# A change to a kernel

A Trainium2 kernel in raw Bass. Each change is traced through the code before it is run; then its result is given, and at the end why.

## The inputs

From the reference program:

~~~python
kernel_name = 'mk_macaron_d1_jaxref_r8_90a7e0'
_drawn_inputs = setup_inputs
def setup_inputs(seed: int=0):
    np.random.seed(seed)
    _w = jnp.asarray
    def _L0_attn_setup():
        import jax, jax.numpy as jnp
        import numpy as np
        N_HEAD = 16
        EPS = 1e-05
        ROPE_BASE = 10000.0
        key = jax.random.key(seed)
        ks = jax.random.split(key, 6)
        B, T, C = (2, 256, 128)
        s = 0.02
        return {'x': jax.random.normal(ks[0], (B, T, C), dtype=jnp.float32), 'wq': jax.random.normal(ks[1], (C, C), dtype=jnp.float32) * s, 'wk': jax.random.normal(ks[2], (C, C), dtype=jnp.float32) * s, 'wv': jax.random.normal(ks[3], (C, C), dtype=jnp.float32) * s, 'wproj': jax.random.normal(ks[4], (C, C), dtype=jnp.float32) * s, 'g_rms': jnp.ones((C // N_HEAD,), dtype=jnp.float32)}
    _L0_attn_in = _L0_attn_setup()
    def _L0_ffn_setup():
        import jax, jax.numpy as jnp
        import numpy as np
        D_MODEL, D_FF, N_EXP = (128, 512, 8)
        key = jax.random.key(seed)
        ks = jax.random.split(key, 8)
        s = lambda fan_in: 1.0 / np.sqrt(fan_in)
        x = jax.random.normal(ks[0], (4, 256, D_MODEL), dtype=jnp.float32)
        Wr = jax.random.uniform(ks[1], (N_EXP, D_MODEL), jnp.float32, -s(D_MODEL), s(D_MODEL))
        br = jax.random.uniform(ks[2], (N_EXP,), jnp.float32, -s(D_MODEL), s(D_MODEL))
        W1 = jax.random.uniform(ks[3], (N_EXP, D_FF, D_MODEL), jnp.float32, -s(D_MODEL), s(D_MODEL))
        b1 = jax.random.uniform(ks[4], (N_EXP, D_FF), jnp.float32, -s(D_MODEL), s(D_MODEL))
        W2 = jax.random.uniform(ks[5], (N_EXP, D_MODEL, D_FF), jnp.float32, -s(D_FF), s(D_FF))
        b2 = jax.random.uniform(ks[6], (N_EXP, D_MODEL), jnp.float32, -s(D_FF), s(D_FF))
        return {'x': x, 'Wr': Wr, 'br': br, 'W1': W1, 'b1': b1, 'W2': W2, 'b2': b2}
    _L0_ffn_in = _L0_ffn_setup()
    _d = {'L0_attn_x': _L0_attn_in['x'], 'L0_attn_wq': _L0_attn_in['wq'], 'L0_attn_wk': _L0_attn_in['wk'], 'L0_attn_wv': _L0_attn_in['wv'], 'L0_attn_wproj': _L0_attn_in['wproj'], 'L0_attn_g_rms': _L0_attn_in['g_rms'], 'L0_ffn_Wr': _L0_ffn_in['Wr'], 'L0_ffn_br': _L0_ffn_in['br'], 'L0_ffn_W1': _L0_ffn_in['W1'], 'L0_ffn_b1': _L0_ffn_in['b1'], 'L0_ffn_W2': _L0_ffn_in['W2'], 'L0_ffn_b2': _L0_ffn_in['b2']}
    _x0 = _d['L0_attn_x']
    _d['L0_attn_x'] = jax.random.normal(jax.random.fold_in(jax.random.key(seed), 1), (16, 256, 128), dtype=_x0.dtype)
    del _x0
    return _d
def setup_inputs(seed=0):
    import zlib
    import numpy as np
    out = dict(_drawn_inputs(seed))
    spreads = {'L0_attn_g_rms': (1.0, 0.6)}
    factors = {'L0_attn_wq': 6.196, 'L0_attn_wk': 8.0, 'L0_attn_wv': 5.443, 'L0_attn_wproj': 5.307}
    for name, (base, spread) in spreads.items():
        noise = np.random.default_rng([zlib.crc32(name.encode()), seed]).standard_normal(out[name].shape)
        drawn = base * np.exp(spread * noise) if base else spread * noise
        out[name] = jnp.asarray(drawn.astype(out[name].dtype))
    for name, factor in factors.items():
        out[name] = (out[name] * factor).astype(out[name].dtype)
    return out
~~~

## The kernel

This version passes the check below. Parts that the changes do not touch are left out, as marked.

~~~python
import concourse.bass as bass
from concourse import mybir
from contextlib import ExitStack
import numpy as np
P = 128
SEQ_TILES = 2
N_SEQ = 16
N_TILES = N_SEQ * SEQ_TILES
T = SEQ_TILES * P
N_HEAD = 16
HD = P // N_HEAD
N_EXP = 8
# ... lines 13 to 15 left out
S_TILES = N_TILES + N_EXP - 1
# ... lines 17 to 21 left out
R_XS = 15
FIRST_XS = 7
R_WS = 3
R_YS = 6
# ... lines 26 to 53 left out
               32: (12,), 33: (13,), 34: (14,), 35: (15,)}
N_LOT = 1 + N_CHUNK
ROW = P + 3
ROW_STEP = P + 16
CAP = N_TILES * P + P
R_X2 = 15
ROUTE_LOTS = ((0, 12), (12, 20), (20, 26), (26, 32))
LAST_LOT = len(ROUTE_LOTS) - 1
POOL_NORM_AT = {32: 0, 45: 1}
POOL_LOGITS_AT = {35: 0, 48: 1}
# ... lines 64 to 72 stand in the diff
STORE_AT.update({n: (2 * n - 98, 2 * n - 97) for n in range(55, 59)})
STORE_AT.update({n: (2 * n - 100, 2 * n - 99) for n in range(60, 63)})
TABLE_AT = 60
# ... lines 76 to 81 stand in the diff
LAST = {"norm": 3, "inverse": 5, "logits": 5, "hot": 6, "seen": 7, "rank": 9, "place": 8,
        "ends": 9, "gaps": 10, "experts": 11, "offsets": 12}
XN_AT = {-20: 0, -16: 1, -10: 2, -8: 3, -2: 4}
GATHER_STEP = [0, 1, 2, 3, 4, 5, 6, 9, 10, 13, 14, 17, 18, 21, 22, 25]
def program(nc, x, wqkvT, wpT, g_rms, wrT, br, w1T, b1, w2T, b2,
            ident, before, ones, expert_rank, tile_start, rope_cos, rope_sin, out):
    F32, F32R, I32, BF16 = mybir.dt.float32, mybir.dt.float32r, mybir.dt.int32, mybir.dt.bfloat16
    ALU, ACT, AX = mybir.AluOpType, mybir.ActivationFunctionType, mybir.AxisListType.X
    ds = bass.ds
    rows = nc.dram_tensor("rows", [N_TILES * P, ROW_STEP], F32).ap()
    slots = nc.dram_tensor("slots", [N_EXP * CAP + P, ROW], F32).ap()
# ... lines 93 to 98 left out
    with ctx:
# ... lines 100 to 103 left out
        def sem(name):
            return ctx.enter_context(nc.semaphore(name))
# ... lines 106 to 108 left out
        Sent = sb("Sent", [P, ROW])
# ... lines 110 to 121 left out
        I = sb("I", [P, P])
# ... lines 123 to 186 left out
        Xs2 = AtCol[:].rearrange("p b d i -> p (b d i)").bitcast(F32)[:, 0:R_X2 * ROW].rearrange("p (u r) -> p u r", r=ROW)
        Xr = sb("Xr", [P, 2, P])
        Pt = sb("Pt", [P, 2, GH, SEQ_TILES, T])
        Xs = Pt[:].rearrange("p u h c t -> p (u h c t)")[:, 0:R_XS * ROW].rearrange("p (u x) -> p u x", x=ROW)
# ... lines 191 to 196 left out
        Ys = sb("Ys", [P, R_YS, P])
# ... lines 198 to 206 left out
        Zero = sb("Zero", [P, HD])
# ... lines 208 to 218 left out
        PS = pb("PS", [P, 8, 512])
# ... lines 220 to 227 left out
        lgT_ps = sem("lgT_ps")
# ... lines 229 to 247 left out
        x2_in = [sem(f"x2_in{u}") for u in range(R_X2)]
# ... lines 249 to 258 left out
        totals_ready = sem("totals_ready")
        after_ready = sem("after_ready")
        counts_ps = sem("counts_ps")
        slots_ready = sem("slots_ready")
        at_col = sem("at_col")
        at_tile = sem("at_tile")
        ids_ready = sem("ids_ready")
        tok_ps = sem("tok_ps")
        tok_ready = sem("tok_ready")
        rows_out = sem("rows_out")
        b1_ps = sem("b1_ps")
# ... lines 270 to 276 stand in the diff
        bs_ready = sem("bs_ready")
        xb_ready = sem("xb_ready")
        h_ps = sem("h_ps")
        hA_ready = sem("hA_ready")
        hB_ready = sem("hB_ready")
        y_ps = sem("y_ps")
# ... lines 283 to 289 stand in the diff
        xn_seq = sem("xn_seq")
        filled6 = sem("filled6")
        emptied6 = sem("emptied6")
        filled7 = sem("filled7")
        emptied7 = sem("emptied7")
        qkT_ps = sem("qkT_ps")
        qkT_ready = sem("qkT_ready")
        ss_sum = sem("ss_sum")
        ss_ready = sem("ss_ready")
        ln_ready = sem("ln_ready")
        rr_ready = sem("rr_ready")
# ... lines 301 to 311 left out
        const_done = sem("const_done")
        block = ctx.enter_context(nc.Block())
        N_ALL = N_SEQ * N_GRP
        N_CONST = 20
# ... lines 316 to 323 left out
        for j in range(GROUPS[1], N_TILES):
            GATHER_AT.setdefault(GATHER_STEP[j - GROUPS[1]], []).append(j)
# ... lines 326 to 378 left out
        def norm_seq(n, ahead=0):
            b = [b for b in range(N_SEQ) if n == N_GRP * b - (11 if b < 3 else 10) - ahead]
            return b[0] if b else -1
        def rank_bank(i):
            return bank_of("rank", i)
        def xt_bank(n):
            return n % 2 if n < SINGLE else 0
        def y_bank(n):
            return 6 + n % 2 if n < SINGLE else 1
        def tile_expert(k, t):
# ... lines 389 to 394 stand in the diff
            return TAIL_TILE <= n < S_TILES
        def count(first, n, u):
            return len([t for t in range(first, n + 1) if t % R_YS == u])
        @block.sync
        def _(sp):
            for dst, src in ((I, ident), (Wr, wrT)):
                sp.dma_start(dst[:], src).then_inc(turn_in, 16)
            for c in range(N_CHUNK):
                a, b = c * CH, (c + 1) * CH
                sp.dma_start(X[:, a:b, :], x_tiles[:, a:b, :]).then_inc(x_in[c], 16)
            for dst, src in ((Before, before), (Br, br.partition_broadcast(P)),
                             (Rank, expert_rank), (Start, tile_start.rearrange("a t -> (a t)").partition_broadcast(P))):
                sp.dma_start(dst[:], src).then_inc(route_in, 16)
            sp.dma_start(B1rows[:], b1.rearrange("(r p) -> r p", p=P)).then_inc(b1_in, 16)
            sp.dma_start(B2row, b2.unsqueeze(0)).then_inc(b2_in, 16)
            half = N_EXP * D_FF // 2
            sp.dma_start(W1[:, 0:half], w1T[:, 0:half]).then_inc(w1_in, 16)
            sp.wait_ge(const_done, N_CONST)
            sp.wait_ge(ln_shift, 1)
            for c in range(N_CHUNK):
                a, b = c * CH, (c + 1) * CH
                sp.dma_start(row_tiles[:, a:b, :], XX[:, a:b, :]).then_inc(rows_out, 16)
            sp.dma_start(W1[:, half:], w1T[:, half:]).then_inc(w1_in, 16)
            for a in (0, half):
                sp.dma_start(W2[:, a:a + half], w2T[:, a:a + half]).then_inc(w2_in, 16)
            def maxima_rows(b):
                sp.wait_ge(*emptied("nmaxT", b))
                for g in range(N_GRP):
                    sp.dma_start(QkT[SPLIT:P:32, (N_GRP * b + g) % R_QK, 0, :].bitcast(F32),
                                 NmaxT[g:P:32, b % 2, :].bitcast(F32)).then_inc(max_in[(N_GRP * b + g) % R_QK], 16)
            def late_loads():
                for dst, src in ((G8, g_rms.partition_broadcast(P)), (Cos, rope_cos), (Sin, rope_sin)):
                    sp.dma_start(dst[:], src).then_inc(rope_in, 16)
                sp.dma_start(Wqkv[:, 0:2 * P], wqkvT[:, 0:2 * P]).then_inc(rope_in, 16)
                sp.dma_start(Wqkv[:, 2 * P + N_EXP:3 * P + N_EXP], wqkvT[:, 2 * P:3 * P]).then_inc(rope_in, 16)
                for g in range(N_GRP):
                    for h in range(GH):
                        at = 2 * GH * HD * (g // 2) + 2 * HD * h + HD * (g % 2)
                        sp.dma_start(Wp[at:at + HD, 0:P], wpT[HD * (GH * g + h):HD * (GH * g + h + 1), :]).then_inc(wp_in, 16)
                sp.dma_start(slots[N_EXP * CAP:N_EXP * CAP + P, :], Sent[:]).then_inc(sent_out, 16)
            for s in range(S_TILES):
                sp.wait_ge(y_ready, s + 1)
                into = mid_first if s < SINGLE else mid_second if s < SECOND else mid
                sp.dma_start(into[s * P:(s + 1) * P, :], Ys[:, s % R_YS, :]).then_inc(y_kept[s % R_YS], 16)
                if s in COPY_TILE:
                    tiles, whole, more = ((SINGLE, mid_first, mid_second), (SECOND, mid_second, mid))[COPY_TILE[s]]
                    for u in range(R_YS):
                        sp.wait_ge(y_kept[u], 16 * count(0, tiles - 1, u))
                    if COPY_TILE[s]:
                        sp.wait_ge(copied, 16)
                    sp.dma_start(more[0:tiles * P, :], whole).then_inc(copied, 16)
                if s == NMAX_TILE:
                    maxima_rows(0)
                if s == LATE_LOADS:
                    late_loads()
# ... lines 450 to 458 stand in the diff
            for i in range(LAST_LOT):
                sp.wait_ge(lot_out[i], 16 * (ROUTE_LOTS[i][1] - ROUTE_LOTS[i][0]))
            for t in range(FULL):
                fetch_tile(t)
            sp.wait_ge(sent_ready, 1)
            for e in range(N_EXP):
                first = sp.value_load(SentI[0:1, e:e + 1], min_val=0, max_val=N_EXP * CAP - P)
                sp.dma_start(slots[ds(first, P), :], Sent[:]).then_inc(sent_out, 16)
            sp.wait_ge(offs_ready, 2)
            sp.wait_ge(sent_out, 16 * (N_EXP + 1))
# ... lines 469 to 476 stand in the diff
            nc.gpsimd.iota(Tile[:], [[1, S_TILES], [0, 2]], channel_multiplier=0, allow_small_or_imprecise_dtypes=True).then_inc(const_done, 1)
            nc.gpsimd.memset(XX[:, :, ROW:ROW_STEP], 0.0).then_inc(const_done, 1)
            nc.gpsimd.iota(FromEnd[:], [[P, N_TILES]], base=-N_TILES * P, channel_multiplier=0, allow_small_or_imprecise_dtypes=True).then_inc(const_done, 1)
            nc.gpsimd.iota(Row[:], [[0, 1]], channel_multiplier=1, allow_small_or_imprecise_dtypes=True).then_inc(const_done, 1)
            nc.gpsimd.memset(Smax[:], 0.0).then_inc(const_done, 1)
            nc.gpsimd.memset(HL[:, :, :, :, :, 3, :].rearrange("p u q t h d -> p (u q t h) d").bitcast(F32), 0.0).then_inc(const_done, 1)
            nc.gpsimd.memset(Vg[:], 0.0).then_inc(const_done, 1)
            nc.gpsimd.iota(Region[:], [[CAP, N_EXP]], channel_multiplier=0, allow_small_or_imprecise_dtypes=True).then_inc(const_done, 1)
            nc.gpsimd.iota(Id[:], [[P, N_TILES]], channel_multiplier=1).then_inc(const_done, 1)
            nc.gpsimd.memset(Sent[:], 0.0).then_inc(const_done, 1)
            pool.wait_ge(const_done, 11)
            nc.gpsimd.iota(Sent[:, P + 2:P + 3].bitcast(I32), [[0, 1]], base=N_TILES * P, channel_multiplier=0).then_inc(const_done, 1)
            nc.gpsimd.memset(Vg[:].rearrange("p u t k c -> p (u t k) c")[:, :, 0:GH * 32]
                             .rearrange("p n (h r) -> p n h r", r=32)[:, :, :, HD:HD + 1], 1.0).then_inc(const_done, 1)
            nc.gpsimd.memset(Zero[:], 0.0).then_inc(const_done, 1)
            nc.gpsimd.memset(HL[:, :, 1, :, :, 3, 0:1].rearrange("p u t h d -> p u (t h) d").bitcast(F32), 1.0).then_inc(const_done, 1)
            nc.gpsimd.memset(Ones[:], 1.0).then_inc(const_done, 1)
            nc.gpsimd.memset(Ranks32[:, 0, :], float(N_TILES)).then_inc(const_done, 1)
            nc.gpsimd.memset(Ranks32[:, 1, :], 0.0).then_inc(const_done, 1)
            nc.gpsimd.memset(Fresh[:], 1.0).then_inc(const_done, 1)
            pool.wait_ge(const_done, N_CONST - 1)
            nc.gpsimd.memset(Fresh[:, :, 0:1], 0.0).then_inc(const_done, 1)
            pool.wait_ge(const_done, N_CONST)
            pool.wait_ge(route_in, 16 * 4)
            pool.wait_ge(turn_in, 16 * 2)
            nc.gpsimd.tensor_scalar(NotBefore, Before[:], -1.0, 1.0, ALU.mult, ALU.add).then_inc(after_ready, 1)
            nc.gpsimd.tensor_copy(Ahead[:], Before[:]).then_inc(after_ready, 1)
            pool.wait_ge(after_ready, 1)
            nc.gpsimd.tensor_tensor(After, NotBefore, I[:], ALU.subtract).then_inc(after_ready, 1)
            def gather(t):
                u = t % R_XS
                if t >= R_XS:
                    pool.wait_ge(y_ready, t - R_XS + 1)
# ... lines 510 to 516 stand in the diff
            def place(i, j):
                if j == ROUTE_LOTS[i][0]:
                    pool.wait_ge(lot_ready, i + 1)
                pool.indirect_dma_start(
                    slots, bass.IndirectOffsetOnAxis(ap=SlotI[:, j:j + 1], axis=0),
                    XX[:, j, 0:ROW], None,
                    bounds_check=N_EXP * CAP - 1, oob_is_err=False).then_inc(lot_out[i], 16)
            def scatter(t):
                n = S_TILES + t
# ... lines 526 to 533 stand in the diff
                    X[:, j, :], None, whole,
                    bass.IndirectOffsetOnAxis(ap=SlotI[:, j:j + 1], axis=0),
                    bounds_check=tiles * P - 1, oob_is_err=False).then_inc(mid_in[lot(j)], 16)
            pool_norms = list(range(POOL_LOTS, N_LOT + 1)) + [N_LOT + 1 + i for i in (*POOL_NORM_AT.values(), LAST_LOT)]
            pool_logits = [*POOL_LOGITS_AT.values(), LAST_LOT]
            def lot_layernorm(i):
                r = LN[i]
                pt, ps = nc.gpsimd.tensor_tensor, nc.gpsimd.tensor_scalar
                done = 3 * pool_norms.index(i)
                if i <= N_LOT:
# ... lines 544 to 557 left out
            def rope(b, tt):
# ... lines 559 to 565 left out
                nc.gpsimd.tensor_tensor(Rot[:, u, :, tt, :].rearrange("p q (h d) -> p q h d", d=HD), heads,
                                        RopeA[:, tt].unsqueeze(2).to_broadcast([P, 2, N_HEAD, HD]), ALU.mult)
                half = HD // 2
                swapped = RotB[:, :, tt, :].rearrange("p q (h d) -> p q h d", d=HD)
                for a, c in ((0, half), (half, 0)):
                    last = nc.gpsimd.tensor_tensor(swapped[:, :, :, a:a + half], heads[:, :, :, c:c + half],
                                                   RopeB[:, tt, :, a:a + half].unsqueeze(2).to_broadcast([P, 2, N_HEAD, half]),
                                                   ALU.mult)
                last.then_inc(rot_terms, 1)
                if tt == 1:
                    j = SEQ_TILES * b
                    pool.wait_ge(std_ready, lot(j))
                    nc.gpsimd.tensor_tensor(Lg[:, j:j + SEQ_TILES, :], QkRaw[:, u, :, 2 * P:2 * P + N_EXP],
                                            Std[:, j:j + SEQ_TILES].unsqueeze(2).to_broadcast([P, SEQ_TILES, N_EXP]),
# ... lines 580 to 582 left out
            def split(b):
# ... lines 584 to 589 left out
                if b >= len(HIGH_TILE):
                    for qk, slots in HIGH:
                        hl = HL[:, u, qk].rearrange("p t h s d -> p (t h) s d")
                        last = nc.gpsimd.tensor_tensor(hl[:, :, slots, :],
                                                       Rn[:, u, n * qk:n * qk + n].unsqueeze(2).to_broadcast([P, n, 2, HD]),
                                                       Zero[:].unsqueeze(1).unsqueeze(1).to_broadcast([P, n, 2, HD]), ALU.add)
# ... lines 596 to 602 left out
            def lot_logits(i):
                r = slice(*ROUTE_LOTS[i])
                shape = [P, r.stop - r.start, N_EXP]
                pool.wait_ge(ln_rstd, N_LOT + 2 + i)
                nc.gpsimd.tensor_tensor(NegMr[:, r], Mean[:, r], Rstd[:, r], ALU.mult).then_inc(lg_terms, 1)
                pool.wait_ge(*emptied("proj", r.stop // SEQ_TILES - 1))
                nc.gpsimd.tensor_tensor(Lg[:, r], Lg[:, r], Rstd[:, r].unsqueeze(2).to_broadcast(shape), ALU.mult).then_inc(lg_terms, 1)
                pool.wait_ge(lg_terms, 2 * pool_logits.index(i) + 2)
                nc.gpsimd.tensor_scalar(NegMr[:, r], NegMr[:, r], -1.0, None, ALU.mult).then_inc(ln_shift, 1)
                nc.gpsimd.tensor_tensor(Lg[:, r], Lg[:, r], Br[:].unsqueeze(1).to_broadcast(shape), ALU.add).then_inc(lg_ready, 1)
            def step(n):
                if n in DRAIN_AT:
                    nc.gpsimd.drain()
                for k, j in enumerate(STORE_AT.get(n, ())):
                    pool.wait_ge(exp_ready, 2 * n + k)
# ... lines 618 to 623 stand in the diff
                    split(norm_seq(n))
                if seq(n, 14) >= 0:
                    rope(seq(n, 14), 1)
                for j in GATHER_AT.get(n, ()):
# ... lines 628 to 637 stand in the diff
            for t in range(FIRST_XS):
                gather(t)
            ahead = list(range(FIRST_XS, S_TILES))
            for t in range(S_TILES):
                pool.wait_ge(y_ready, t + 1)
                for _ in range(GATHERS.get(t, 1)):
                    if ahead:
                        gather(ahead.pop(0))
                for j in EARLY_LOADS.get(t, ()):
                    if j == 0:
                        stored(SINGLE)
                        pool.wait_ge(tables_ready, 1)
                    if j == GROUPS[0]:
                        stored(SECOND)
                        pool.wait_ge(copied, 16)
                    fetch(j)
                for n in RAMP_POOL.get(t, ()):
                    step(n)
            stored(S_TILES)
            pool.wait_ge(copied, 16 * 2)
            for n in range(RAMP_END, END):
# ... lines 659 to 673 stand in the diff
                pe.wait_ge(x_in[c], 16)
                if c >= len(TURN_BANKS):
                    pe.wait_ge(xnT_ready, c - len(TURN_BANKS) + 1)
                for u in range(CH):
                    last = nc.tensor.transpose(PS[:, TURN_BANKS[c % len(TURN_BANKS)], u * P:(u + 1) * P], X[:, CH * c + u, :], I[:])
                last.then_inc(xnT_ps, 1)
            def logits(r):
                pe.wait_ge(xnT_ready, CH * (r + 1))
                for i in range(CH):
                    last = nc.tensor.matmul(PS[32 * i:32 * i + 32, LGT_BANKS[r], :], Wr32[:], XT[:, CH * r + i, :],
                                            start=True, stop=True)
                last.then_inc(lgT_ps, 1)
# ... lines 686 to 720 left out
            def experts(k):
# ... lines 722 to 743 left out
                def down(t):
# ... lines 745 to 750 left out
                    if n >= SINGLE:
                        pe.wait_ge(y_ready, n)
                    elif n >= 2:
                        pe.wait_ge(y_ready, n - 1)
                    for c in range(FC):
                        last = nc.tensor.matmul(PS[:, y_bank(n), 0:P], HsT[:, n % 2, c, :],
# ... lines 757 to 760 left out
                for t in range(S_TILES + 1):
                    if k:
                        for n in DRAIN_FIRST.get(t, ()):
                            step(n)
                        if t == LAST["rank"]:
# ... lines 766 to 772 left out
                    if k:
                        for n in DRAIN_SECOND.get(t, ()):
# ... lines 775 to 779 left out
                    if not k:
# ... lines 781 to 784 left out
                        for n in RAMP_PE.get(t, ()):
                            step(n)
            def fill_const(count):
                for _ in range(count):
                    nc.tensor.matmul(PS[:, 7, :], Col[:, :, 0], Col[:].rearrange("p c i -> p (c i)").unsqueeze(1).to_broadcast([P, 2, 2 * P]),
# ... lines 790 to 889 left out
            def wp_turn():
                pe.wait_ge(wp_in, 16 * N_HEAD)
                pe.wait_ge(y_ready, SINGLE)
# ... lines 893 to 911 left out
            def step(n):
# ... lines 913 to 916 left out
                if n == 0:
                    pe.wait_ge(y_ready, S_TILES)
# ... lines 919 to 936 left out
            pe.wait_ge(const_done, 1)
# ... lines 938 to 969 left out
        def _(act):
            def copy(dst, src):
                return nc.scalar.activation(dst, src, ACT.Copy)
# ... lines 973 to 980 left out
            def chunk_copy(c):
                act.wait_ge(xnT_ps, c + 1)
                copy(XT[:, c, :], PS[:, TURN_BANKS[c % len(TURN_BANKS)], :]).then_inc(xnT_ready, 1)
            def logits_copy(r):
                act.wait_ge(lgT_ps, r + 1)
                copy(LgT[:, r, :], PS[:, LGT_BANKS[r], :]).then_inc(lgT_ready, 1)
            def ids():
                act.wait_ge(at_tile, 1)
                act.wait_ge(const_done, N_CONST)
                nc.scalar.activation(Ids[:, :, 1, :, :], AtTile[:], ACT.Copy, scale=Row[:, 0:1]).then_inc(ids_ready, 1)
            def experts(k):
                K0 = k * S_TILES
                def x_evacuate(t):
# ... lines 994 to 997 left out
                    copy(XsT[:, n % 2, :], PS[:, xt_bank(n), 0:P]).then_inc(xsT_ready, 1)
# ... lines 999 to 1008 left out
                def w_copy(t):
# ... lines 1010 to 1013 left out
                    copy(Ws[:, n % R_WS, :], W1[:, ds(e * D_FF, D_FF)]).then_inc(ws_ready, 1)
# ... lines 1015 to 1019 left out
                def run():
                    x_evacuate(0)
                    for t in range(S_TILES):
                        if k:
                            for n in DRAIN_FIRST.get(t, ()):
                                step(n)
                            if t == LAST["inverse"]:
# ... lines 1027 to 1034 left out
                        if k:
                            for n in DRAIN_SECOND.get(t, ()):
                                step(n)
                        else:
                            if t == WP_TURN:
                                act.wait_ge(wpT_ps, 1)
                                copy(WpT[:], PS[:, 7, 0:P]).then_inc(wpT_ready, 1)
                            if t in INVERSE_TILE:
                                inverse_deviation(INVERSE_TILE[t])
                            for n in RAMP_ACT.get(t, ()):
# ... lines 1045 to 1048 left out
            def exps(m, pair):
                if pair == 0:
                    act.wait_ge(score_ps, m + 1)
                    if m == 0:
                        act.wait_ge(y_ready, S_TILES)
# ... lines 1054 to 1056 left out
            def yu_copy(j):
# ... lines 1058 to 1061 left out
                copy(YuT[:, j % N_GRP, :], PS[:, 6, 0:T]).then_inc(emptied6, 1)
# ... lines 1063 to 1067 left out
            def turn_copy(n):
                b, c = seq(n, -7), seq(n, 17)
                act.wait_ge(*filled("turn", n))
                if b >= 0:
                    last = copy(YnT[:], PS[:, 7, 0:T])
                if c >= 0:
                    if c >= 2:
                        act.wait_ge(*filled("qkv1", c - 2))
                    last = copy(XnT[:, c % 2, 0:T], PS[:, 7, T:2 * T])
# ... lines 1077 to 1083 left out
            def qkv_copy(b, tt):
# ... lines 1085 to 1088 left out
                copy(QkRaw[:, b % 2, tt, :], PS[:, bank_of(f"qkv{tt}", b), 0:2 * P + N_EXP])
                copy(Vg[:, b % R_V, tt, :, 0:GH * 32].rearrange("p k (h r) -> p k h r", r=32)[:, :, :, 0:HD],
                     PS[:, bank_of(f"qkv{tt}", b), 2 * P + N_EXP:3 * P + N_EXP].rearrange("p (k h d) -> p k h d", k=N_GRP, d=HD)).then_inc(emptied(f"qkv{tt}", b)[0], 1)
            def qkT_copy(m):
# ... lines 1093 to 1095 left out
                copy(QkT[:, m % R_QK].rearrange("p q t -> p (q t)"), PS[:, qkT_bank(m), :]).then_inc(qkT_copied(m)[0], 1)
# ... lines 1097 to 1119 left out
            def high(b):
                u, n = b % 2, SEQ_TILES * N_HEAD
                act.wait_ge(rn_ready, b + 1)
                for qk, slots in HIGH:
                    hl = HL[:, u, qk].rearrange("p t h s d -> p (t h) s d")
                    last = copy(hl[:, :, slots, :], Rn[:, u, n * qk:n * qk + n].unsqueeze(2).to_broadcast([P, n, 2, HD]))
                last.then_inc(hi_ready, 1)
            def step(n):
# ... lines 1128 to 1147 left out
                if norm_seq(n, 1) >= 0:
                    inverse_root(norm_seq(n, 1))
# ... lines 1150 to 1156 left out
            for c in range(6):
                chunk_copy(c)
            logits_copy(0)
            for c in range(6, N_CHUNK):
                chunk_copy(c)
            logits_copy(1)
            inverse_deviation(0)
            act.wait_ge(b1_ps, 1)
            copy(B1T[:], PS[:, 4, 0:N_EXP * FC]).then_inc(b1_ready, 1)
            for i, bank in enumerate(B2_BANKS):
# ... lines 1167 to 1172 stand in the diff
            run()
            begin, run = experts(1)
            for n in range(RAMP_END, TAIL):
                step(n)
                if n == TAIL - 3:
                    begin()
            run()
        @block.vector
        def _(dve):
            def link(ins):
# ... lines 1183 to 1215 left out
            def scaled_logits(r, logits):
                shape = [P, r.stop - r.start, N_EXP]
                link(tt_(Lg[:, r], logits, Rstd[:, r].unsqueeze(2).to_broadcast(shape), ALU.mult))
                link(tt_(Lg[:, r], Lg[:, r], Br[:].unsqueeze(1).to_broadcast(shape), ALU.add))
            def one_hot(r):
                shape = [P, r.stop - r.start, N_EXP]
                over_experts = lambda a: a.unsqueeze(2).to_broadcast(shape)
                ranks = Rank[:].unsqueeze(1).to_broadcast(shape)
# ... lines 1224 to 1226 left out
            def pick(r):
                shape = [P, r.stop - r.start, N_EXP]
                over_experts = lambda a: a.unsqueeze(2).to_broadcast(shape)
                ranks = Rank[:].unsqueeze(1).to_broadcast(shape)
# ... lines 1231 to 1236 left out
            def slot_numbers(r, groups=()):
                shape = [P, r.stop - r.start, N_EXP]
                if groups:
                    a, b, c = groups
                    for k, (lo, hi) in enumerate(((0, a), (a, b), (b, c))):
                        last = tt_(Place[:, lo:hi], Seen[:, lo:hi], Bases[:, k].unsqueeze(1).to_broadcast([P, hi - lo, N_EXP]), ALU.add)
                    link(last)
                    past, far = [P, c - a, N_EXP], [P, c - b, N_EXP]
                    tt_(Lg[:, a:c], Place[:, a:c], Ends[:, 0].unsqueeze(1).to_broadcast(past), ALU.is_ge)
                    link(tt_(Far, Place[:, b:c], Limit[:].unsqueeze(1).to_broadcast(far), ALU.is_ge))
                    tt_(Lg[:, a:c], Lg[:, a:c], Jump[:, 0].unsqueeze(1).to_broadcast(past), ALU.mult)
                    link(tt_(Far, Far, Jump[:, 1].unsqueeze(1).to_broadcast(far), ALU.mult))
                    link(tt_(Place[:, a:c], Place[:, a:c], Lg[:, a:c], ALU.add))
                    link(tt_(Place[:, b:c], Place[:, b:c], Far, ALU.add))
                else:
                    link(tt_(Place[:, r], Seen[:, r], Base[:].unsqueeze(1).to_broadcast(shape), ALU.add))
# ... lines 1253 to 1262 left out
            def tile_experts(a, b, into):
                shape = [P, b - a, N_EXP]
                link(tt_(ExpC[:, a:b], End[:].unsqueeze(1).to_broadcast(shape),
                         Start[:, 0:b - a].unsqueeze(2).to_broadcast(shape), ALU.is_le))
                link(nc.vector.tensor_reduce(ExpF[:, a:b], ExpC[:, a:b], AX, ALU.add))
                return ts_(into[:, a:b], ExpF[:, a:b], float(N_EXP - 1), None, ALU.min)
            def tile_offsets(a, b):
                shape = [P, b - a, N_EXP]
                link(tt_(ExpC[:, a:b], ExpC[:, a:b], Gap[:].unsqueeze(1).to_broadcast(shape), ALU.mult))
                link(nc.vector.tensor_reduce(OffF[:, a:b], ExpC[:, a:b], AX, ALU.add))
                link(tt_(OffF[:, a:b], OffF[:, a:b], Start[:, 0:b - a], ALU.add))
            def lot_logits(i):
                r = slice(*ROUTE_LOTS[i])
                row_shift(i + 1)
                dve.wait_ge(*emptied("proj", r.stop // SEQ_TILES - 1))
                scaled_logits(r, Lg[:, r])
# ... lines 1279 to 1324 left out
            def route():
                every = slice(0, N_TILES)
                for r in range(2):
                    half = slice(r * N_TILES // 2, (r + 1) * N_TILES // 2)
                    dve.wait_ge(logits_ps, r + 1)
                    last = tt_(Lg[:, half].rearrange("p (i u) e -> p u i e", u=CH),
                               PS[:, LG_BANKS[r], :].rearrange("p (u i x) -> p u i x", u=CH, i=CH)[:, :, :, 0:N_EXP],
                               Rstd[:, half].rearrange("p (i u) -> p u i", u=CH).unsqueeze(3).to_broadcast([P, CH, CH, N_EXP]),
# ... lines 1333 to 1335 left out
                link(tt_(Lg[:], Lg[:], Br[:].unsqueeze(1).to_broadcast([P, N_TILES, N_EXP]), ALU.add))
                one_hot(every)
                pick(every)
                dve.wait_ge(const_done, N_CONST)
# ... lines 1340 to 1354 left out
                tt_(Bases[:], PS[:, 3, 3 * N_EXP:6 * N_EXP].rearrange("p (k e) -> p k e", e=N_EXP),
                    Base[:].unsqueeze(1).to_broadcast([P, 3, N_EXP]), ALU.add)
# ... lines 1357 to 1361 left out
                dve.wait_ge(const_done, N_CONST)
                link(nc.vector.tensor_copy(DivF[:], Div[:]))
                def pairs(v):
                    return v.rearrange("p (b i) -> p b i", i=2).unsqueeze(2)
                wide = [P, N_PAIR, S_TILES, 2]
                tt_(AtTile[:], Tile[:].unsqueeze(1).to_broadcast(wide), pairs(DivF[:]).to_broadcast(wide), ALU.is_equal).then_inc(at_tile, 1)
                dve.wait_ge(at_tile, 1)
                tt_(Ids[:, :, 0, :, :], AtTile[:], pairs(FromEnd[:]).to_broadcast(wide), ALU.mult).then_inc(ids_ready, 1)
                half = [P, COL_TILES // 2, P, 2]
                for b in (slice(c, c + COL_TILES // 2) for c in range(0, N_PAIR, COL_TILES // 2)):
                    tt_(AtCol[:, b], Col[:].unsqueeze(1).to_broadcast(half),
                        pairs(ModF[:])[:, b].to_broadcast(half), ALU.is_equal).then_inc(at_col, 1)
# ... lines 1374 to 1377 left out
                dve.wait_ge(ids_ready, 2)
                link(tt_(ExpC2, Ends[:].rearrange("p k e -> p (k e)").unsqueeze(1).to_broadcast(wide),
                         Start[:].unsqueeze(2).to_broadcast(wide), ALU.is_le))
                link(nc.vector.tensor_reduce(ExpF[:], ExpC2, AX, ALU.add))
                link(nc.vector.tensor_copy(ExpI[:], ExpF[:]))
                ts_(ExpI[:], ExpI[:], N_EXP - 1, None, ALU.bitwise_and).then_inc(slots_ready, 1)
                dve.wait_ge(slots_ready, 1)
                dve.wait_ge(b1_ready, 1)
                dve.wait_ge(b2_ready, 1)
            def experts(k):
# ... lines 1388 to 1394 stand in the diff
                    ts_(Xr[:, n % 2, :], xs[:, u, 0:P], xs[:, u, P:P + 1], xs[:, u, P + 1:P + 2],
                        ALU.mult, ALU.add).then_inc(xr_ready, 1)
                def load(t):
                    n = K0 + t
                    e = dve.value_load(tile_expert(k, t), min_val=0, max_val=N_EXP - 1)
                    if n >= 2:
                        dve.wait_ge(hA_ready, n - 1)
                        dve.wait_ge(hB_ready, relus(n - 1))
                    nc.vector.tensor_copy(Bs[:, n % 2, :], B1T[:, ds(e * FC, FC)]).then_inc(bs_ready, 1)
                    xs = Xs2[:, t % R_X2, 0:P] if k else Xs[:, t % R_XS, 0:P]
                    tt_(xs, xs, B2[:, ds(e * P, P)], ALU.add).then_inc(xb_ready, 1)
                def relu(t):
                    n = K0 + t
                    dve.wait_ge(h_ps, n + 1)
                    dve.wait_ge(bs_ready, n + 1)
                    if n >= 2:
                        dve.wait_ge(y_ps, n - 1)
                    for c in range(2, FC):
                        last = ts_(HsT[:, n % 2, c, :], PS[:, h_bank(n) + 1, (c - 2) * P:(c - 1) * P],
                                   Bs[:, n % 2, c:c + 1], 0.0, ALU.add, ALU.max)
                    last.then_inc(hB_ready, 1)
                def output(t):
# ... lines 1417 to 1429 stand in the diff
                load(0)
                for t in range(S_TILES + 1):
                    if not k and tail(t):
                        maxima(t - TAIL_TILE, 0)
                    elif t < S_TILES:
                        relu(t)
                    if t + 2 < S_TILES:
                        scale(t + 2)
                    if t + 1 < S_TILES:
                        if k and t + 1 == FULL:
                            dve.wait_ge(slots_ready, 3)
# ... lines 1441 to 1443 left out
                    if k:
                        for n in DRAIN_FIRST.get(t, ()) + DRAIN_SECOND.get(t, ()):
                            step(n)
                        last_lot(t)
                    else:
# ... lines 1449 to 1456 left out
                        for n in RAMP_DVE.get(t, ()):
# ... lines 1458 to 1463 left out
            def rope_tables():
                half = HD // 2
                dve.wait_ge(rope_in, 16 * 5)
                for qk in range(2):
                    scale = HD ** -0.5 if qk == 0 else 1.0
                    for a, c in ((0, half), (half, 0)):
                        wide = [P, SEQ_TILES, half]
                        g_same = G8[:, a:a + half].unsqueeze(1).to_broadcast(wide)
                        g_swap = G8[:, c:c + half].unsqueeze(1).to_broadcast(wide)
# ... lines 1473 to 1495 left out
            def normalise(b):
                u = b % 2
                dve.wait_ge(rr_ready, b + 1)
                dve.wait_ge(rot_ready, SEQ_TILES * (b + 1))
                if b >= 2:
                    dve.wait_ge(hl_ready, b - 1)
                n = SEQ_TILES * 2 * N_HEAD
                tt_(Rn[:, u], Rot[:, u].rearrange("p q t (h d) -> p (q t h) d", d=HD),
                    Rr[:, u].unsqueeze(2).to_broadcast([P, n, HD]), ALU.mult).then_inc(rn_ready, 1)
# ... lines 1505 to 1520 left out
            def y_normalise(b):
# ... lines 1522 to 1527 left out
                tt_(Yn[:].rearrange("p t (n j d) -> p (t n) j d", j=2, d=HD), yb[:, :, :, 0:HD],
                    Rden[:].unsqueeze(3).to_broadcast([P, SEQ_TILES * N_HEAD // 2, 2, HD]), ALU.mult)\
                    .then_inc(emptied7, 1)
            def residual(b):
                dve.wait_ge(*filled("proj", b))
                xs = X[:, SEQ_TILES * b:SEQ_TILES * (b + 1), :]
# ... lines 1534 to 1536 left out
                tt_(xs, ps[:, :, 0:P], xs, ALU.add)
# ... lines 1538 to 1548 left out
            def step(n):
# ... lines 1550 to 1558 left out
                    maxima(n + MAX_LEAD, 1)
                if n < 0:
                    if n in XN_AT:
                        xn(XN_AT[n])
                elif seq(n, 20) >= 0:
                    xn(seq(n, 20))
                if late(n):
                    small_take(n)
                if n in STATS_AT:
                    reload(STATS_AT[n])
                    if STATS_AT[n] < POOL_LOTS:
# ... lines 1570 to 1577 stand in the diff
                    layernorm(N_LOT + 1 + NORM_AT[n])
                if n in LOGITS_AT:
                    lot_logits(LOGITS_AT[n])
                if n in HOT_AT:
                    if HOT_AT[n] < len(POOL_LOGITS_AT):
                        dve.wait_ge(lg_ready, HOT_AT[n] + 1)
                    one_hot(slice(*ROUTE_LOTS[HOT_AT[n]]))
                if n in PICK_AT:
# ... lines 1586 to 1591 stand in the diff
                i = len(ROUTE_LOTS) - 1
                r = slice(*ROUTE_LOTS[i])
                if t == LAST["hot"]:
                    dve.wait_ge(lg_ready, len(POOL_LOGITS_AT) + 1)
                    one_hot(r)
                if t == LAST["seen"]:
                    pick(r)
                    lot_seen(i)
                if t == LAST["place"]:
                    lot_take(i)
                    lot_place(i)
                if t == LAST["ends"]:
                    rest_ends()
                if t == LAST["gaps"]:
                    rest_gaps()
                if t == LAST["experts"]:
                    rest_experts()
                if t == LAST["offsets"]:
# ... lines 1610 to 1667 left out
~~~

## The check

Each version is built for the chip and then run in the instruction-level simulator with its race detector on. The run must end, and the outputs must be finite and agree with the reference within bounds. A version can fail by a data race, a semaphore race, a deadlock, NaN or inf, wrong values, a read of memory that it has not written, or a refusal by the build. The simulator fills memory that was never written with NaN and refuses most reads of bytes that still belong to an earlier tile.

## Change 1, to the kernel above

~~~diff
--- before.py
+++ after.py
@@ -64,9 +64,9 @@
 NORM_AT = {56: 2}
 INVERSE_AT = {34: 0, 47: 1, 57: 2}
 LOGITS_AT = {57: 2}
-HOT_AT = {38: 0, 50: 1, 57: 2}
+HOT_AT = {37: 0, 49: 1, 57: 2}
 PICK_AT = {38: 0, 50: 1, 57: 2}
-SEEN_AT = {39: 0, 51: 1, 57: 2}
+SEEN_AT = {38: 0, 50: 1, 57: 2}
 RANK_AT = {41: 0, 53: 1, 59: 2}
 PLACE_AT = {42: 0, 54: 1, 59: 2}
 STORE_AT = {n: (n - 43,) for n in range(43, 55)}
@@ -76,6 +76,8 @@
 FULL = ROUTE_LOTS[LAST_LOT - 1][1] - N_EXP + 1
 TAIL = 65
 DRAIN_AT = (43, 55)
+LAST_STORES = {9: 1, 10: 1, 11: 1, 12: 1, 13: 1, 14: 1}
+CATCH_UP = (17, 20, 23, 26, 29, 32)
 LATE_LOADS = 3
 DRAIN_FIRST = {1: (65,)}
 DRAIN_SECOND = {2: (66, 67), 3: (68,)}
@@ -270,7 +272,7 @@
         b1_ready = sem("b1_ready")
         b2_ps = sem("b2_ps")
         b2_ready = sem("b2_ready")
-        xs_in = [sem(f"xs_in{u}") for u in range(R_XS)]
+        ring_moved = [sem(f"ring_moved{u}") for u in range(R_XS)]
         ws_ready = sem("ws_ready")
         xsT_ps = sem("xsT_ps")
         xsT_ready = sem("xsT_ready")
@@ -283,7 +285,6 @@
         y_ready = sem("y_ready")
         copied = sem("copied")
         y_kept = [sem(f"y_kept{u}") for u in range(R_YS)]
-        y_out = [sem(f"y_out{u}") for u in range(R_YS)]
         mid_in = [None] + [sem(f"mid_in{i}") for i in range(1, N_LOT + 1)]
         lot_stats = sem("lot_stats")
         lot_terms = sem("lot_terms")
@@ -389,6 +390,8 @@
             return (Exp2I if k and t >= FULL else ExpI)[0:1, t:t + 1]
         def h_bank(n):
             return 4 if tail(n) else 2 + 2 * (n % 2)
+        def scattered(t):
+            return 16 * (len(range(t % R_X2, S_TILES, R_XS)) + t // R_X2 + 1)
         def relus(n):
             return n - min(max(n - TAIL_TILE, 0), S_TILES - TAIL_TILE)
         def tail(n):
@@ -450,9 +453,8 @@
             for b in range(1, N_SEQ):
                 maxima_rows(b)
             def fetch_tile(t):
-                n = S_TILES + t
                 if t >= R_X2:
-                    sp.wait_ge(y_out[(n - R_X2) % R_YS], 16 * count(S_TILES, n - R_X2, (n - R_X2) % R_YS))
+                    sp.wait_ge(ring_moved[t % R_X2], scattered(t - R_X2))
                 first = sp.value_load(OffI[0:1, t:t + 1], min_val=0, max_val=N_EXP * CAP)
                 sp.dma_start(Xs2[:, t % R_X2, :], slots[ds(first, P), :]).then_inc(x2_in[t % R_X2], 16)
             sp.wait_ge(offs_ready, 1)
@@ -469,8 +471,8 @@
             sp.wait_ge(lot_out[LAST_LOT], 16 * (ROUTE_LOTS[LAST_LOT][1] - ROUTE_LOTS[LAST_LOT][0]))
             for t in range(FULL, S_TILES):
                 fetch_tile(t)
-            for u in range(R_YS):
-                sp.wait_ge(y_out[u], 16 * count(S_TILES, 2 * S_TILES - 1, u))
+            for t in range(S_TILES - R_X2, S_TILES):
+                sp.wait_ge(ring_moved[t % R_X2], scattered(t))
         @block.gpsimd
         def _(pool):
             nc.gpsimd.iota(Col[:], [[1, P], [0, 2]], channel_multiplier=0, allow_small_or_imprecise_dtypes=True).then_inc(const_done, 1)
@@ -510,7 +512,7 @@
                 pool.indirect_dma_start(
                     Xs[:, u, 0:P + 2], None, rows,
                     bass.IndirectOffsetOnAxis(ap=TokI[:, t:t + 1], axis=0),
-                    bounds_check=N_TILES * P - 1, oob_is_err=False).then_inc(xs_in[u], 16)
+                    bounds_check=N_TILES * P - 1, oob_is_err=False).then_inc(ring_moved[u], 16)
             def stored(tiles):
                 for u in range(R_YS):
                     pool.wait_ge(y_kept[u], 16 * count(0, tiles - 1, u))
@@ -526,8 +528,8 @@
                 pool.wait_ge(y_ready, n + 1)
                 pool.indirect_dma_start(
                     out, bass.IndirectOffsetOnAxis(ap=Xs2[:, t % R_X2, P + 2:P + 3].bitcast(I32), axis=0),
-                    Ys[:, n % R_YS, :], None,
-                    bounds_check=N_TILES * P - 1, oob_is_err=False).then_inc(y_out[n % R_YS], 16)
+                    Xs2[:, t % R_X2, 0:P], None,
+                    bounds_check=N_TILES * P - 1, oob_is_err=False).then_inc(ring_moved[t % R_X2], 16)
             def fetch(j):
                 whole, tiles = (mid_first, SINGLE) if j < GROUPS[0] else (mid_second, SECOND) if j < GROUPS[1] else (mid, S_TILES)
                 pool.indirect_dma_start(
@@ -618,6 +620,8 @@
                     place([i for i, (a, b) in enumerate(ROUTE_LOTS) if a <= j < b][0], j)
                 if STATS_AT.get(n - 1, 0) >= POOL_LOTS:
                     lot_layernorm(STATS_AT[n - 1])
+                if n in POOL_LOGITS_AT:
+                    lot_logits(POOL_LOGITS_AT[n])
                 if seq(n, 16) >= 0:
                     rope(seq(n, 16), 0)
                 if norm_seq(n) > 0:
@@ -628,10 +632,6 @@
                     fetch(j)
                 if n in POOL_NORM_AT:
                     lot_layernorm(N_LOT + 1 + POOL_NORM_AT[n])
-                if n in POOL_LOGITS_AT:
-                    lot_logits(POOL_LOGITS_AT[n])
-            pool.wait_ge(lgT_ps, 2)
-            nc.gpsimd.memset(Xs, 0.0).then_inc(const_done, 1)
             pool.wait_ge(const_done, N_CONST + 1)
             pool.wait_ge(rows_out, 16 * N_CHUNK)
             pool.wait_ge(tok_ready, 1)
@@ -659,15 +659,18 @@
                 step(n)
             nc.gpsimd.drain()
             last = list(range(*ROUTE_LOTS[LAST_LOT]))
+            owed = []
             for t in range(S_TILES):
-                for _ in range(2):
-                    if t > LAST["place"] and last:
-                        place(LAST_LOT, last.pop(0))
                 if t == LAST["norm"]:
                     lot_layernorm(N_LOT + 1 + LAST_LOT)
                 if t == LAST["logits"]:
                     lot_logits(LAST_LOT)
-                scatter(t)
+                owed.append(t)
+                pool.wait_ge(y_ready, S_TILES + t + 1)
+                for _ in range(LAST_STORES.get(t, 0)):
+                    place(LAST_LOT, last.pop(0))
+                for _ in range(0 if t in LAST_STORES else 2 if t in CATCH_UP else 1):
+                    scatter(owed.pop(0))
         @block.tensor
         def _(pe):
             def turn_chunk(c):
@@ -1167,6 +1170,8 @@
                 act.wait_ge(b2_ps, i + 1)
                 last = nc.scalar.activation(B2[:, i * D_FF:(i + 1) * D_FF], PS[:, bank, :], ACT.Copy, scale=0.5)
             last.then_inc(b2_ready, 1)
+            act.wait_ge(const_done, N_CONST)
+            copy(Xs, Zero[:, 0:1].unsqueeze(1).to_broadcast([P, R_XS, ROW])).then_inc(const_done, 1)
             ids()
             begin, run = experts(0)
             begin()
@@ -1388,7 +1393,7 @@
                 K0 = k * S_TILES
                 def scale(t):
                     n = K0 + t
-                    u, ring, sems, xs = (t % R_X2, R_X2, x2_in, Xs2) if k else (t % R_XS, R_XS, xs_in, Xs)
+                    u, ring, sems, xs = (t % R_X2, R_X2, x2_in, Xs2) if k else (t % R_XS, R_XS, ring_moved, Xs)
                     dve.wait_ge(sems[u], 16 * (t // ring + 1))
                     if n >= 2:
                         dve.wait_ge(xsT_ps, n - 1)
@@ -1417,13 +1422,10 @@
                     n = K0 + t
                     dve.wait_ge(y_ps, n + 1)
                     dve.wait_ge(xb_ready, n + 1)
-                    if n >= R_YS:
-                        if n - R_YS < S_TILES:
-                            dve.wait_ge(y_kept[n % R_YS], 16 * count(0, n - R_YS, n % R_YS))
-                        else:
-                            dve.wait_ge(y_out[n % R_YS], 16 * count(S_TILES, n - R_YS, n % R_YS))
+                    if not k and n >= R_YS:
+                        dve.wait_ge(y_kept[n % R_YS], 16 * count(0, n - R_YS, n % R_YS))
                     xs = Xs2[:, t % R_X2, 0:P] if k else Xs[:, t % R_XS, 0:P]
-                    nc.vector.scalar_tensor_tensor(out=Ys[:, n % R_YS, :], in0=PS[:, y_bank(n), 0:P], scalar=0.5, in1=xs,
+                    nc.vector.scalar_tensor_tensor(out=xs if k else Ys[:, n % R_YS, :], in0=PS[:, y_bank(n), 0:P], scalar=0.5, in1=xs,
                                                    op0=ALU.mult, op1=ALU.add).then_inc(y_ready, 1)
                 scale(0)
                 scale(1)
@@ -1570,8 +1572,6 @@
                         layernorm(STATS_AT[n])
                 if seq(n, 13) >= 0:
                     sums(seq(n, 13))
-                if norm_seq(n) >= 0:
-                    normalise(norm_seq(n))
                 if n in PLACE_AT:
                     lot_place(PLACE_AT[n])
                 if n in NORM_AT:
@@ -1586,6 +1586,8 @@
                     pick(slice(*ROUTE_LOTS[PICK_AT[n]]))
                 if n in SEEN_AT:
                     lot_seen(SEEN_AT[n])
+                if norm_seq(n) >= 0:
+                    normalise(norm_seq(n))
                 if n == TABLE_AT:
                     full_table()
             def last_lot(t):
~~~

### Trace

1. Hunks in order.
- `HOT_AT` moves 38→37 and 50→49; `SEEN_AT` moves 39→38 and 51→50.
- `LAST_STORES` and `CATCH_UP` are new tables.
- `xs_in` becomes `ring_moved` (15 semaphores); `y_out` goes.
- `scattered(t)` is new.
- `fetch_tile` and the final sync waits use `ring_moved`; `gather` increments it.
- `scatter` reads `Xs2[:, u, 0:P]` instead of `Ys` and increments `ring_moved`.
- Pool `step`: `lot_logits` moves ahead of `rope`. Pool's `Xs` memset and its `lgT_ps` wait go.
- The last pool loop gets an `owed` queue.
- ACT zeroes `Xs` before `ids()`.
- `scale` waits on `ring_moved`; `output` writes `xs` in place for k=1 and drops its wait there.
- DVE `normalise` moves after `lot_seen`.

2. Constants: `S_TILES` = 32+8-1 = 39, both rings are 15, and `FULL` = 26-8+1 = 19.

3. `ring_moved` counts. Gathers t=0..38 give slots 0..8 three each (48) and slots 9..14 two each (32). `scattered(0)` = 16*(3+0+1) = 64: three gathers plus one scatter. `scattered(9)` = 16*(2+1) = 48. `scattered(15)` = 16*(3+2) = 80. At the end t=24..29 waits for 64 on slots 9..14 (2 gathers + 2 scatters), and t=30..38 waits for 96 on slots 0..8 (3+3). All totals match the increments issued.

4. Can one wait be met by other increments? The Trainium skill warns that two DMAs in flight on one semaphore can fill each other's count. For gathers, `gather(15)` waits `y_ready` ≥ 1. That output follows `scale(0)`, which waited `ring_moved[0]` ≥ 16, so gather 0 has fully landed. Gather 30 waits `y_ready` ≥ 16 and sees gather 15 the same way. Scatter 0 waits `y_ready` ≥ 40, after every first-pass scale. Scatter 15 waits `y_ready` ≥ 55, which needs `scale(15)`, hence `x2_in[0]` from fetch 15, hence the sync wait for 64. Only one DMA per ring semaphore is ever in flight.

5. In-place output. `output` for k=1 reads PSUM and `xs`, then writes the same elements of `xs`. Input and output coincide exactly. `dve.wait_ge(xb_ready, n + 1)` covers the B2 add. Columns P..P+2 are untouched, so the I32 index column survives. The scatter waits `y_ready` ≥ n+1 before it reads. The next writer of the slot is fetch t+15, behind `sp.wait_ge(ring_moved[t % R_X2], scattered(t - R_X2))`. The one PSUM input is legal for the Vector engine.

6. Removed waits in `output`. `y_kept` and `y_out` protected `Ys`. Second-pass outputs no longer write `Ys`, so its last first-pass stores are never overwritten. First-pass outputs keep the `y_kept` wait, for instance n=6 waits `y_kept[0]` ≥ 16.

7. The `owed` queue. t=0..8 scatters 0..8. t=9..14 places the six tiles 26..31 and scatters nothing. t=15 scatters 9, t=16 scatters 10, t=17 scatters 11 and 12, t=18 scatters 13, t=19 scatters 14, t=20 scatters 15 and 16. Each `CATCH_UP` step cuts the lag by one; t=32 scatters 31 and 32, and t=38 scatters 38. Total 9+24+6 = 39, and `last` is popped exactly six times.

8. Could that queue deadlock with the fetches? Fetch 24 needs scatter 9, issued at pool t=15, whose wait is for output 15. Fetch 29 needs scatter 14 at t=19; fetch 31 needs scatter 16 at t=20; fetch 38 needs scatter 23 at t=26. Even with the DVE scaling two tiles ahead, each needed scatter depends on an output well before the fetched tile.

9. Places against the second fetch group. Sync reaches `lot_out[LAST_LOT]` after fetches 0..18. The last place runs at pool t=14 after `y_ready` ≥ 54, output 14. Around DVE trips 14 and 15 `scale(t + 2)` needs at most tile 17, already in the first group, whose slot wait is scatter 2. Tile 19 is first scaled at trip 17, so the chain has slack. `lot_ready` comes from `lot_place` at DVE t=8, and `offs_ready` from t=12, before output 14. No cycle appears.

10. ACT zeroing. Source `Zero[:, 0:1].unsqueeze(1)` is [P,1,1] broadcast to [P,15,131], matching `Xs`. `Zero` is filled by pool under `const_done`, and ACT waits for `N_CONST`. The removed `lgT_ps` ≥ 2 wait is replaced by ACT's own `logits_copy(1)`. The ACT increment can occur only at 20, so it cannot help anyone's `N_CONST` wait pass early; pool then waits for 21 before gathers. Pool's 20 increments do not need ACT to pass this point.

11. Does anything pool wrote itself share the `Xs` bytes? `NotBefore` and `After` are views whose declarations are left out. Pool order once placed the memset after them, and ACT has no printed wait for `after_ready`. Their addresses cannot be read here, so no fault is claimed.

12. Pool `lot_logits` at steps 35 and 48. For n=35 and n=48 the residues of `norm_seq` (2 mod 4 for b ≥ 3, taking `N_GRP` = 4) do not match. The body of `seq` is not printed, but if it follows the same pattern, `rope(…, 0)` at 48 would be b=16, out of range. `GATHER_STEP` ends at 25. The move then reorders almost nothing. The inputs are still awaited through `ln_rstd` and `emptied("proj", …)`.

13. Earlier `HOT_AT`. DVE step 37 waits `lg_ready` ≥ 1 from pool step 35; step 49 waits for 2 from pool step 48. Pool 48 holds a place waiting `exp_ready` 96, exponentials through 47. These rest on DVE work that leads them, such as `normalise` ten steps ahead. `pick` still follows `one_hot`, and `lot_seen` follows `pick` in one step, as the printed `LAST["seen"]` case also orders them. Their scratch lines are left out.

14. `normalise` at n=38 (b=12) and n=50 (b=15) now follows `pick` and `lot_seen`, and at n=42 (b=13) it follows `lot_place`. Its own `rr_ready`, `rot_ready` and `hl_ready` waits move with it. The consumers wait `rn_ready`. The place's rank work at step 41 precedes the scores that need b=13.

15. Weighing. Semaphore totals, slot reuse and the owed queue all close. The riskiest new access is the scatter reading `Xs2` while the ring refills, closed by the sync wait on `scattered(t - R_X2)`. What remains is hidden aliasing under the ACT zero and unseen waits in `lot_seen`. A pass is the forecast.

Verdict before the run: it passes the check (chance of passing: 83 in 100).

### Result

The version passed the check. It also gave the right result on a Trainium2 chip.

## Why change 1 passed

A near version failed with a semaphore race:

~~~text
SemaphoreRace: Pool (I-1952) increments semaphore 212:y_out3 from 16 to 32 and is not ordered after SP (I-493)'s wait for it >= 16, which can be met by Pool (I-1903) (incremented it to 16) and also by this update: on hardware the wait may pass after either.
~~~

From that version to this one:

~~~diff
--- before.py
+++ after.py
@@ -273,5 +273,5 @@
         b2_ps = sem("b2_ps")
         b2_ready = sem("b2_ready")
-        xs_in = [sem(f"xs_in{u}") for u in range(R_XS)]
+        ring_moved = [sem(f"ring_moved{u}") for u in range(R_XS)]
         ws_ready = sem("ws_ready")
         xsT_ps = sem("xsT_ps")
@@ -286,5 +286,4 @@
         copied = sem("copied")
         y_kept = [sem(f"y_kept{u}") for u in range(R_YS)]
-        y_out = [sem(f"y_out{u}") for u in range(R_YS)]
         mid_in = [None] + [sem(f"mid_in{i}") for i in range(1, N_LOT + 1)]
         lot_stats = sem("lot_stats")
@@ -392,4 +391,6 @@
         def h_bank(n):
             return 4 if tail(n) else 2 + 2 * (n % 2)
+        def scattered(t):
+            return 16 * (len(range(t % R_X2, S_TILES, R_XS)) + t // R_X2 + 1)
         def relus(n):
             return n - min(max(n - TAIL_TILE, 0), S_TILES - TAIL_TILE)
@@ -453,7 +454,6 @@
                 maxima_rows(b)
             def fetch_tile(t):
-                n = S_TILES + t
                 if t >= R_X2:
-                    sp.wait_ge(y_out[(n - R_X2) % R_YS], 16 * count(S_TILES, n - R_X2, (n - R_X2) % R_YS))
+                    sp.wait_ge(ring_moved[t % R_X2], scattered(t - R_X2))
                 first = sp.value_load(OffI[0:1, t:t + 1], min_val=0, max_val=N_EXP * CAP)
                 sp.dma_start(Xs2[:, t % R_X2, :], slots[ds(first, P), :]).then_inc(x2_in[t % R_X2], 16)
@@ -472,6 +472,6 @@
             for t in range(FULL, S_TILES):
                 fetch_tile(t)
-            for u in range(R_YS):
-                sp.wait_ge(y_out[u], 16 * count(S_TILES, 2 * S_TILES - 1, u))
+            for t in range(S_TILES - R_X2, S_TILES):
+                sp.wait_ge(ring_moved[t % R_X2], scattered(t))
         @block.gpsimd
         def _(pool):
@@ -513,5 +513,5 @@
                     Xs[:, u, 0:P + 2], None, rows,
                     bass.IndirectOffsetOnAxis(ap=TokI[:, t:t + 1], axis=0),
-                    bounds_check=N_TILES * P - 1, oob_is_err=False).then_inc(xs_in[u], 16)
+                    bounds_check=N_TILES * P - 1, oob_is_err=False).then_inc(ring_moved[u], 16)
             def stored(tiles):
                 for u in range(R_YS):
@@ -530,5 +530,5 @@
                     out, bass.IndirectOffsetOnAxis(ap=Xs2[:, t % R_X2, P + 2:P + 3].bitcast(I32), axis=0),
                     Xs2[:, t % R_X2, 0:P], None,
-                    bounds_check=N_TILES * P - 1, oob_is_err=False).then_inc(y_out[n % R_YS], 16)
+                    bounds_check=N_TILES * P - 1, oob_is_err=False).then_inc(ring_moved[t % R_X2], 16)
             def fetch(j):
                 whole, tiles = (mid_first, SINGLE) if j < GROUPS[0] else (mid_second, SECOND) if j < GROUPS[1] else (mid, S_TILES)
@@ -1394,5 +1394,5 @@
                 def scale(t):
                     n = K0 + t
-                    u, ring, sems, xs = (t % R_X2, R_X2, x2_in, Xs2) if k else (t % R_XS, R_XS, xs_in, Xs)
+                    u, ring, sems, xs = (t % R_X2, R_X2, x2_in, Xs2) if k else (t % R_XS, R_XS, ring_moved, Xs)
                     dve.wait_ge(sems[u], 16 * (t // ring + 1))
                     if n >= 2:
~~~

The weakest place is completion counting of the output scatters, now that `output` for k=1 waits on no scatter. The near version kept `y_out[n % R_YS]`, six semaphores, over a ring of 15 `Xs2` slots. The pair is scatters 0 and 6 (n=39 and 45, both 3 mod 6), the first two increments of `y_out3`. Fetch 15 waits `y_out3` ≥ 16, but output 6 does not need fetch 15, so scatter 6 may be in flight beside scatter 0. The message says the 16 to 32 update is not ordered after SP's wait. The Trainium skill gives the chip's side: two DMAs in flight on one semaphore can fill each other's count.

In the kernel before, `output` waited `y_out` for n-6 before raising `y_ready`, so scatter 6 could not start until scatter 0 had finished.

Here the semaphore follows the slot: `.then_inc(ring_moved[t % R_X2], 16)`. Its next scatter, 15, needs `y_ready` ≥ 55, hence `x2_in[0]`, hence fetch 15, which stands behind `sp.wait_ge(ring_moved[t % R_X2], scattered(t - R_X2))`, a wait for 64. Each later increment is thus ordered after the SP wait. The gathers' 48 on slot 0 are ordered by the waits in `scale`, and all precede scatter 0's `y_ready` ≥ 40.

The trace in hindsight. The forecast was right. Step 4 decided it: it asked whether another increment could meet the wait and followed the chain from scatter 15 back to the fetch's wait for 64; step 3's totals (64, 48, 80, final 64 and 96) recount correctly. Step 6 names only `Ys` as what the removed waits protected; they also kept scatters sharing a semaphore apart. The result settles, for this check and the one chip run, step 11's doubt about what shares the `Xs` bytes. Steps 9, 12 and 13 rested partly on left-out bodies of `lot_place`, `seq` and `lot_seen`, and step 12 on a guessed `N_GRP` of 4.

To carry over. When a DMA's source moves to a ring of another length and the old slot waits are dropped, check that its completion semaphores are indexed by the new ring, and that each reuse is ordered after every wait on the earlier count, or after the increments which that wait counted.
